# Per-operand load semaphores in the expert FFN pass, with a uniform last-tile mask in routing, a dropped constant and small tidying

A Trainium2 kernel in raw Bass, reviewed for correctness before it was run.

## The reference

~~~python
import numpy as np
import jax
import jax.numpy as jnp
def _softmax(x, axis=-1):
    return jax.nn.softmax(x, axis=axis)
def _gelu(x):
    return jax.nn.gelu(x, approximate=True)
def _silu(x):
    return jax.nn.silu(x)
def _sigmoid(x):
    return jax.nn.sigmoid(x)
def _layernorm(x, axis=-1, eps=1e-05):
    m = jnp.mean(x, axis=axis, keepdims=True)
    v = jnp.var(x, axis=axis, keepdims=True)
    return (x - m) / jnp.sqrt(v + eps)
def _scatter_add(tgt, idx, src, axis=0):
    return tgt.at[idx].add(src)
def _segment_sum(src, seg, n):
    return jax.ops.segment_sum(src, seg, n)
kernel_name = 'mk_gnn_ffn_d1_gnn_r8_18bf41'
def setup_inputs(seed: int=0):
    np.random.seed(seed)
    _w = jnp.asarray
    def _rec_inputs():
        import jax
        import jax.numpy as jnp
        _gk = jax.random.key(seed)
        x = -0.0003713 + 1 * jax.random.normal(jax.random.fold_in(_gk, 1), (6250, 256), jnp.float32)
        src = jax.random.randint(jax.random.fold_in(_gk, 2), (200000,), 0, 6250, jnp.int32)
        dst = jax.random.randint(jax.random.fold_in(_gk, 3), (200000,), 0, 6250, jnp.int32)
        _o = jnp.argsort(dst, stable=True)
        src = src[_o]
        dst = dst[_o]
        edge_type_64 = jax.random.randint(jax.random.fold_in(_gk, 12), (200000,), 0, 64, jnp.int32)
        return (x, src, dst, edge_type_64)
    x, src, dst, edge_type_64 = _rec_inputs()
    def _L0_gnn_setup():
        import jax, jax.numpy as jnp
        import numpy as np
        N_NODES = 6250
        N_EDGES = 62500
        IN_DIM = 256
        HID = 64
        HEADS = 4
        N_REL = 64
        key = jax.random.key(seed)
        ks = jax.random.split(key, 16)
        s = 0.02
        return {'node_features': jax.random.normal(ks[0], (N_NODES, IN_DIM), jnp.float32), 'edge_index': jax.random.randint(ks[1], (2, N_EDGES), 0, N_NODES, jnp.int32), 'edge_relations': jax.random.randint(ks[2], (N_EDGES,), 0, N_REL, jnp.int32), 'query_emb': jax.random.normal(ks[3], (IN_DIM,), jnp.float32), 'Wq': jax.random.normal(ks[4], (IN_DIM, HID * HEADS), jnp.float32) * s, 'bq': jnp.zeros((HID * HEADS,), jnp.float32), 'Wk': jax.random.normal(ks[5], (IN_DIM, HID * HEADS), jnp.float32) * s, 'bk': jnp.zeros((HID * HEADS,), jnp.float32), 'Wv': jax.random.normal(ks[6], (IN_DIM, HID * HEADS), jnp.float32) * s, 'bv': jnp.zeros((HID * HEADS,), jnp.float32), 'rel_w': jax.random.normal(ks[7], (N_REL, HID), jnp.float32) * s, 'Wo': jax.random.normal(ks[8], (HID * HEADS, IN_DIM), jnp.float32) * s, 'bo': jnp.zeros((IN_DIM,), jnp.float32), 'gamma': jnp.ones((IN_DIM,), jnp.float32), 'beta': jnp.zeros((IN_DIM,), jnp.float32)}
    _L0_gnn_all = _L0_gnn_setup()
    _L0_gnn_in = {k: v for k, v in _L0_gnn_all.items() if k in ('query_emb', 'Wq', 'bq', 'Wk', 'bk', 'Wv', 'bv', 'rel_w', 'Wo', 'bo', 'gamma', 'beta')}
    del _L0_gnn_all
    def _L0_ffn_setup():
        import jax, jax.numpy as jnp
        import numpy as np
        TOP_K = 2
        LN_EPS = 1e-05
        key = jax.random.key(seed)
        ks = jax.random.split(key, 8)
        B, S, D, E, H = (16, 1024, 256, 8, 1024)
        x = jax.random.normal(ks[0], (B, S, D), dtype=jnp.float32)
        Wr = jax.random.normal(ks[1], (D, E), dtype=jnp.float32) * 0.1
        br = jnp.zeros((E,), dtype=jnp.float32)
        ln_g = jnp.ones((E, D), dtype=jnp.float32)
        ln_b = jnp.zeros((E, D), dtype=jnp.float32)
        W1 = jax.random.normal(ks[2], (E, D, H), dtype=jnp.float32) * (1.0 / np.sqrt(D))
        b1 = jnp.zeros((E, H), dtype=jnp.float32)
        W2 = jax.random.normal(ks[3], (E, H, D), dtype=jnp.float32) * (1.0 / np.sqrt(H))
        b2 = jnp.zeros((E, D), dtype=jnp.float32)
        return {'x': x, 'Wr': Wr, 'br': br, 'ln_g': ln_g, 'ln_b': ln_b, 'W1': W1, 'b1': b1, 'W2': W2, 'b2': b2}
    _L0_ffn_all = _L0_ffn_setup()
    _L0_ffn_in = {k: v for k, v in _L0_ffn_all.items() if k in ('Wr', 'br', 'ln_g', 'ln_b', 'W1', 'b1', 'W2', 'b2')}
    del _L0_ffn_all
    return {'x': x, 'src': src, 'dst': dst, 'edge_type_64': edge_type_64, 'L0_gnn_query_emb': _L0_gnn_in['query_emb'], 'L0_gnn_Wq': _L0_gnn_in['Wq'], 'L0_gnn_bq': _L0_gnn_in['bq'], 'L0_gnn_Wk': _L0_gnn_in['Wk'], 'L0_gnn_bk': _L0_gnn_in['bk'], 'L0_gnn_Wv': _L0_gnn_in['Wv'], 'L0_gnn_bv': _L0_gnn_in['bv'], 'L0_gnn_rel_w': _L0_gnn_in['rel_w'], 'L0_gnn_Wo': _L0_gnn_in['Wo'], 'L0_gnn_bo': _L0_gnn_in['bo'], 'L0_gnn_gamma': _L0_gnn_in['gamma'], 'L0_gnn_beta': _L0_gnn_in['beta'], 'L0_ffn_Wr': _L0_ffn_in['Wr'], 'L0_ffn_br': _L0_ffn_in['br'], 'L0_ffn_ln_g': _L0_ffn_in['ln_g'], 'L0_ffn_ln_b': _L0_ffn_in['ln_b'], 'L0_ffn_W1': _L0_ffn_in['W1'], 'L0_ffn_b1': _L0_ffn_in['b1'], 'L0_ffn_W2': _L0_ffn_in['W2'], 'L0_ffn_b2': _L0_ffn_in['b2']}
def reference(x, src, dst, edge_type_64, L0_gnn_query_emb, L0_gnn_Wq, L0_gnn_bq, L0_gnn_Wk, L0_gnn_bk, L0_gnn_Wv, L0_gnn_bv, L0_gnn_rel_w, L0_gnn_Wo, L0_gnn_bo, L0_gnn_gamma, L0_gnn_beta, L0_ffn_Wr, L0_ffn_br, L0_ffn_ln_g, L0_ffn_ln_b, L0_ffn_W1, L0_ffn_b1, L0_ffn_W2, L0_ffn_b2):
    import jax
    import jax.numpy as jnp
    def _L0_gnn_ref(node_features, edge_index, edge_relations, query_emb, Wq, bq, Wk, bk, Wv, bv, rel_w, Wo, bo, gamma, beta):
        import jax, jax.numpy as jnp
        import numpy as np
        N_NODES = 6250
        N_EDGES = 62500
        IN_DIM = 256
        HID = 64
        HEADS = 4
        N_REL = 64
        N = node_features.shape[0]
        D = rel_w.shape[1]
        H = Wq.shape[1] // D
        enh = node_features + 0.1 * query_emb[None, :]
        Q = (enh @ Wq + bq).reshape(N, H, D)
        K = (enh @ Wk + bk).reshape(N, H, D)
        V = (enh @ Wv + bv).reshape(N, H, D)
        src, dst = (edge_index[0], edge_index[1])
        rel = rel_w[edge_relations]
        mod_k = K[src] + 0.2 * rel[:, None, :]
        scores = jnp.einsum('ehd,ehd->eh', Q[dst], mod_k) / D ** 0.5
        seg_max = jax.ops.segment_max(scores, dst, num_segments=N)
        ex = jnp.exp(scores - seg_max[dst])
        denom = jax.ops.segment_sum(ex, dst, num_segments=N)
        w = ex / denom[dst]
        agg = jax.ops.segment_sum(w[:, :, None] * V[src], dst, num_segments=N)
        deg = jax.ops.segment_sum(jnp.ones((src.shape[0],), jnp.float32), dst, num_segments=N)
        msgs = jnp.where(deg[:, None, None] > 0, agg, V)
        out = msgs.reshape(N, H * D) @ Wo + bo
        x = out + node_features
        mu = jnp.mean(x, axis=-1, keepdims=True)
        var = jnp.var(x, axis=-1, keepdims=True)
        return (x - mu) / jnp.sqrt(var + 1e-05) * gamma + beta
    def _L0_ffn_ref(x, Wr, br, ln_g, ln_b, W1, b1, W2, b2):
        import jax, jax.numpy as jnp
        import numpy as np
        TOP_K = 2
        LN_EPS = 1e-05
        B, S, D = x.shape
        N = B * S
        xt = x.reshape(N, D)
        logits = xt @ Wr + br
        probs = jax.nn.softmax(logits, axis=-1)
        top_p, top_idx = jax.lax.top_k(probs, TOP_K)
        weights = top_p / top_p.sum(axis=-1, keepdims=True)
        mu = xt.mean(axis=-1, keepdims=True)
        var = ((xt - mu) ** 2).mean(axis=-1, keepdims=True)
        xn = (xt - mu) * jax.lax.rsqrt(var + LN_EPS)
        xe = xn[None, :, :] * ln_g[:, None, :] + ln_b[:, None, :]
        h = jax.nn.gelu(jnp.einsum('end,edh->enh', xe, W1) + b1[:, None, :], approximate=False)
        y = jnp.einsum('enh,ehd->end', h, W2) + b2[:, None, :]
        y_tok = jnp.transpose(y, (1, 0, 2))
        sel = jnp.take_along_axis(y_tok, top_idx[:, :, None], axis=1)
        out = (weights[:, :, None] * sel).sum(axis=1)
        return out.reshape(B, S, D)
    edge_index = jnp.stack([src, dst])
    x = x + _L0_gnn_ref(_layernorm(x, axis=-1), edge_index, edge_type_64, L0_gnn_query_emb, L0_gnn_Wq, L0_gnn_bq, L0_gnn_Wk, L0_gnn_bk, L0_gnn_Wv, L0_gnn_bv, L0_gnn_rel_w, L0_gnn_Wo, L0_gnn_bo, L0_gnn_gamma, L0_gnn_beta)
    x = x + _L0_ffn_ref(_layernorm(x, axis=-1)[None], L0_ffn_Wr, L0_ffn_br, L0_ffn_ln_g, L0_ffn_ln_b, L0_ffn_W1, L0_ffn_b1, L0_ffn_W2, L0_ffn_b2)[0]
    return x
_drawn_inputs = setup_inputs
def setup_inputs(seed=0):
    import zlib
    import numpy as np
    out = dict(_drawn_inputs(seed))
    spreads = {'L0_gnn_bq': (0.0, 0.8),
     'L0_gnn_bk': (0.0, 2.0),
     'L0_gnn_bv': (0.0, 0.298),
     'L0_gnn_bo': (0.0, 0.1),
     'L0_gnn_gamma': (1.0, 0.2),
     'L0_gnn_beta': (0.0, 0.1),
     'L0_ffn_br': (0.0, 0.1),
     'L0_ffn_ln_g': (1.0, 0.2),
     'L0_ffn_ln_b': (0.0, 0.307),
     'L0_ffn_b1': (0.0, 0.302),
     'L0_ffn_b2': (0.0, 0.1)}
    factors = {'L0_gnn_query_emb': 4.971,
     'L0_gnn_Wq': 8.0,
     'L0_gnn_Wk': 8.0,
     'L0_gnn_Wv': 3.039,
     'L0_gnn_rel_w': 51.329}
    for name, (base, spread) in spreads.items():
        noise = np.random.default_rng([zlib.crc32(name.encode()), seed]).standard_normal(out[name].shape)
        drawn = base * np.exp(spread * noise) if base else spread * noise
        out[name] = jnp.asarray(drawn.astype(out[name].dtype))
    for name, factor in factors.items():
        out[name] = (out[name] * factor).astype(out[name].dtype)
    return out
~~~

## The kernel before

This version passed the check below.

Parts that the change does not touch are left out, as marked.

~~~python
from contextlib import ExitStack
import numpy as np
import concourse.bass as bass
from concourse import mybir
from concourse.alu_op_type import AluOpType as ALU
ACT = mybir.ActivationFunctionType
AX = mybir.AxisListType
F32 = mybir.dt.float32
F32R = mybir.dt.float32r
BF16 = mybir.dt.bfloat16
I32 = mybir.dt.int32
U32 = mybir.dt.uint32
P = 128
N, D = 6250, 256
H, HD = 4, 64
DC = D // P
E = 200000
NREL = 64
W = P // H
TG = 6
G = TG * P
NG = -(-E // G)
GH = G // 2
CW = HD + 1
KVW = D + H * CW
GE = 125
GS = E // GE
NT = -(-N // P)
LAST = N - P
QW = N + W + 22
AR = 50 * P
RN = 7
NX, FF = 8, 1024
FC = FF // P
BT = 256
CAP = N + BT + 22
NB = (2 * N - NX) // BT + NX
BPE = -(-N // BT)
EPS = 1e-5
BIG = 2.0 ** 100
FLOOR = -1e28
SCALE = HD ** -0.5
class Tile:
    def __init__(self, t, slot, rnd, live, first):
        self.t, self.slot, self.rnd, self.live, self.first = t, slot, rnd, live, first
def pipeline(eng, n, lo, hi, unroll, warm, step):
    def at(s_static, r, k, base):
        def T(off):
# ... lines 49 to 60 left out
    for s in range(warm + loops * unroll, n + hi):
        step(at(s, None, 0, 0))
def hold(eng, sem, value):
    eng.wait_ge(sem, value)
    eng.nop(nofuse=True)
def lay_constants():
    p = np.arange(P)
    q = np.arange(P)
    ident = np.eye(P, dtype=np.float32)
    first = (((q % W) == 0)[None, :] & ((p // W)[:, None] == (q // W)[None, :])).astype(np.float32)
    pen = np.zeros((P, P), np.float32)
    for r in range(W + 2):
        pen[NREL + r] = np.where((q % W) == r, 0.0, -BIG)
    match = np.zeros((P, 1), np.float32)
    match[:NREL, 0] = np.arange(NREL)
    match[NREL:NREL + W + 1, 0] = np.arange(W + 1)
    match[NREL + W + 1, 0] = -1
    inwin = (p % W).astype(np.float32)[:, None]
    isfirst = ((p % W) == 0).astype(np.float32)[:, None]
    before = (p[:, None] < q[None, :]).astype(np.float32)
    parts = dict(ident=ident, first=first, pen=pen, before=before, ones=np.ones((P, P), np.float32),
                 match=match, inwin=inwin, isfirst=isfirst,
                 eps=np.full((P, 1), EPS, np.float32),
                 iota8=np.tile(np.arange(NX, dtype=np.float32), (P, 1)),
                 rank8=np.tile(NX - np.arange(NX, dtype=np.float32), (P, 1)),
                 restart=np.tile((np.arange(NX * RN) % RN > 0).astype(np.float32), (P, 1)),
                 cap8=np.tile(np.arange(NX, dtype=np.float32) * CAP, (P, 1)),
                 lastrows=(p >= P - (N - (NT - 1) * P)).astype(np.float32)[:, None],
                 fills=np.tile(np.arange(BPE, dtype=np.float32) * BT, (P, 1)),
                 nospare=np.zeros((P, 2), np.float32),
                 spare=np.where((p < P - (N - (NT - 1) * P))[:, None], NX * CAP + p[:, None] + [0, P],
                                0).astype(np.float32),
                 steps=np.tile(np.arange(NB, dtype=np.float32), (P, 1)))
    at, cols = {}, 0
    for name, a in parts.items():
        at[name] = (cols, cols + a.shape[1])
        cols += a.shape[1]
    return np.concatenate(list(parts.values()), 1), at
CONSTS, CAT = lay_constants()
def edge_pass(nc, ctx, cst, QT, kv_dram, src_dram, featx_dram, feat_t_dram, agg_dram, bases, flag, penc, relT):
    def sb(name, shape, dt=F32):
        return ctx.enter_context(nc.sbuf_tensor(name, shape, dt))
    def sem(name):
        return ctx.enter_context(nc.semaphore(name))
    R = 4
    NR = NREL + W + 2
# ... lines 107 to 119 left out
    psK = ctx.enter_context(nc.psum_tensor("psK", [P, 2, 512], F32))
    psD = ctx.enter_context(nc.psum_tensor("psD", [P, 2, 512], F32))
    psP = ctx.enter_context(nc.psum_tensor("psP", [P, 2, 512], F32))
    psA = ctx.enter_context(nc.psum_tensor("psA", [P, 512], F32))
    psX = ctx.enter_context(nc.psum_tensor("psX", [P, 512], F32))
    MX, MC, MM, NM, AL = (slice(i, i + 1) for i in range(5))
# ... lines 126 to 147 left out
    LO, HI, WARM = -1, 2, 6
    with nc.Block() as blk:
# ... lines 150 to 242 left out
        def _(dve):
# ... lines 244 to 251 left out
            def step(T):
# ... lines 253 to 256 left out
                if a.live:
# ... lines 258 to 262 left out
                    dve.tensor_scalar(carry[a.slot][:, :], cst("first"), flag[:, bass.ds(a.t, 1)], None,
                                      ALU.mult).then_inc(s_carry, 1)
                    dve.wait_ge(s_rows[a.slot], (a.rnd + 1) * 32)
                    if a.first >= R:
                        dve.wait_ge(s_d, a.t - (R - 1))
# ... lines 268 to 279 left out
                if c.live:
                    dve.wait_ge(s_cas, c.t + 1)
                    if c.first >= R:
                        dve.wait_ge(s_out[c.slot], c.rnd * (16 * H))
                    dve.tensor_tensor(acc[c.slot][:, :], psA[:, 0:CW], carried[c.slot][:, :],
                                      ALU.add).then_inc(s_acc, 1)
# ... lines 286 to 297 left out
        def _(pe):
            pe.wait_ge(s_init, 3)
            halves = [slice(a * P // DC, (a + 1) * P // DC) for a in range(DC)]
            def step(T):
                g, a = T(0), T(-1)
                def k_turned(j):
                    half, third = j % 2, j // 2
                    if a.first >= 1 or j >= 2:
                        pe.wait_ge(s_kTa if half else s_kTv, a.t * 2 + third)
                    for t in range(3):
                        mm = pe.transpose(psK[:, half, t * P:(t + 1) * P],
                                          kv[a.slot][:, third * 3 + t, half * P:(half + 1) * P], ident)
                    mm.then_inc(s_pk, 1)
                if a.live:
                    pe.wait_ge(s_kv[a.slot], (a.rnd + 1) * (16 * TG))
                    k_turned(0)
                    k_turned(1)
# ... lines 315 to 373 left out
def prepare(nc, ctx, cst, io, dram, QT, bases, flag, penc, relT, unfit):
    def sb(name, shape, dt=F32):
        return ctx.enter_context(nc.sbuf_tensor(name, shape, dt))
    def sem(name):
        return ctx.enter_context(nc.semaphore(name))
    R = 4
# ... lines 380 to 407 left out
    psT = ctx.enter_context(nc.psum_tensor("p_psT", [P, 512], F32))
    psKV = [ctx.enter_context(nc.psum_tensor(f"p_psKV{i}", [P, 512], F32)) for i in range(2)]
    psQ = [ctx.enter_context(nc.psum_tensor(f"p_psQ{i}", [P, 512], F32)) for i in range(2)]
    psQT = ctx.enter_context(nc.psum_tensor("p_psQT", [P, 512], F32))
# ... lines 412 to 433 left out
    NSRC = NG * G
    with nc.Block() as blk:
        @blk.sync
        def _(sp):
            for a in range(DC):
                rowsl = slice(a * P, (a + 1) * P)
                sp.dma_start(wkv[:, a, 0:D], io["Wk"][rowsl, :]).then_inc(s_w, 16)
                sp.dma_start(wkv[:, a, D:2 * D], io["Wv"][rowsl, :]).then_inc(s_w, 16)
                sp.dma_start(wq[:, a, :], io["Wq"][rowsl, :]).then_inc(s_w, 16)
            for j, name in enumerate(("bq", "bk", "bv", "bo")):
                sp.dma_start(bias[:, j, :], io[name].rearrange("(a d) -> a d", a=1).to_broadcast([P, D])
                             ).then_inc(s_w, 16)
            sp.dma_start(qe[:, :], io["query"].rearrange("(a d) -> a d", a=1).to_broadcast([P, D])
                         ).then_inc(s_w, 16)
            for b in range(2):
                sp.dma_start(relraw[:, b * HD:(b + 1) * HD], io["rel"]).then_inc(s_w, 16)
            with nc.allow_non_contiguous_dma("the first edge's node of each group"):
                sp.dma_start(bases[0:1, :], io["dst"].rearrange("(a e) -> a e", a=1)[:, 0:E:G]).then_inc(s_w, 16)
            def step(T):
                g = T(0)
# ... lines 454 to 471 left out
        def _(pool):
            for c, (g0, n) in enumerate(chunks):
                whole = min(n, full - g0)
                for j, name in enumerate(("dst", "etype")):
                    if whole < n:
                        pool.memset(edge[c][j][:, :], 0 if j else 1000000).then_inc(s_zero, 1)
                        pool.wait_ge(s_zero, 1 + j)
                    pool.dma_start(edge[c][j][0:whole, :],
# ... lines 480 to 506 left out
            def step(T):
                g = T(0)
                pool.wait_ge(s_ln, g.t * 3 + 2)
                if g.first >= R:
                    pool.wait_ge(s_st[g.slot], g.rnd * 32)
                pool.tensor_tensor(xnb[g.slot][:, :], xn[g.slot][:, :], bias[:, 3, :], ALU.add).then_inc(s_xb, 1)
            pool.wait_ge(s_w, 16 * 14)
            pipeline(pool, NT, 0, 0, R, R, step)
        @blk.scalar
# ... lines 516 to 532 left out
        def _(dve):
            count = [0]
            def link(ins):
                count[0] += 1
                ins.then_inc(s_set, 1)
                dve.wait_ge(s_set, count[0])
            dve.memset(QT[:, :, N:QW], 0.0)
            for i in range(R):
                dve.memset(kvrow[i][:, :], 1.0)
            link(dve.memset(misfit[:, :], 0.0))
            for c, (g0, n) in enumerate(chunks):
                dve.wait_ge(s_e[c], 16 * (4 if g0 + n > full else 2))
                link(dve.tensor_copy(epos[0:n, :], edge[c][0][0:n, :]))
                link(dve.tensor_scalar(epos2[0:n, :], epos[0:n, :], epos[0:n, 0:1], float(W),
# ... lines 547 to 552 left out
                link(dve.tensor_copy(feat[c][1][0:n, :].rearrange("g (t p) -> g t p", t=TG),
                                     edge[c][1][0:n, :].rearrange("g (p t) -> g t p", t=TG)))
            dve.wait_ge(s_w, 16 * 14)
            link(dve.tensor_scalar(qe01[:, :], qe[:, :], 0.1, None, ALU.mult))
            link(dve.tensor_copy(basef[0:1, :], bases[0:1, :]))
# ... lines 558 to 574 left out
            def step(T):
                g, f, c = T(0), T(1), T(4)
                if g.live:
                    dve.wait_ge(s_x[g.slot], (g.rnd + 1) * 16)
                    dve.bn_stats(stat[g.slot][:, 0:6], xin[g.slot][:, :]).then_inc(s_bn, 1)
                if f.live:
# ... lines 581 to 583 left out
                if c.live:
                    dve.wait_ge(s_mm, c.t + 1)
                    if c.first >= R:
                        dve.wait_ge(s_st[c.slot], c.rnd * 32)
                    kvr, pkv = kvrow[c.slot], psKV[c.slot % 2]
                    dve.tensor_tensor(kvr[:, 0:D], pkv[:, 0:D], bias[:, 1, :], ALU.add).then_inc(s_ev, 1)
# ... lines 590 to 614 left out
        def _(pe):
            pe.wait_ge(s_w, 16 * 14)
            pe.transpose(psQT[:, 0:NREL], relraw[:, :], ident[0:NREL, 0:NREL]).then_inc(s_pb, 1)
            pe.wait_ge(s_set, 3 + 6 * len(chunks))
            pe.matmul(psT[:, 0:NG], cst("ones")[0:1, :], basef[0:1, :], start=True, stop=True).then_inc(s_pb, 1)
            pe.wait_ge(s_set, 3 + 6 * len(chunks) + 4)
            pe.matmul(psKV[0][0:1, 0:1], misfits[:, 0:1], cst("ones")[:, 0:1], start=True, stop=True
# ... lines 622 to 657 left out
def any_order_pass(nc, ctx, cst, io, dram, QT):
    def sb(name, shape, dt=F32):
        return ctx.enter_context(nc.sbuf_tensor(name, shape, dt))
# ... lines 661 to 684 left out
    psB = ctx.enter_context(nc.psum_tensor("g_psB", [P, 512], F32))
    psS = ctx.enter_context(nc.psum_tensor("g_psS", [P, 512], F32))
# ... lines 687 to 689 left out
    with ExitStack() as c:
        laid, stored = c.enter_context(nc.semaphore("g_laid")), c.enter_context(nc.semaphore("g_stored"))
# ... lines 692 to 704 left out
    with ExitStack() as c:
        turned, copied, stored = counters = [c.enter_context(nc.semaphore(f"g_q{n}")) for n in
# ... lines 707 to 727 left out
    with ExitStack() as c:
        loaded, gathered, stepped, weighed, summed, written = counters = [
            c.enter_context(nc.semaphore(f"g_{n}")) for n in
# ... lines 731 to 809 left out
CHAINS = dict(A=4, B=3, C=5, D=4, E=3, R=14, S=12)
def after_edges(nc, ctx, cst, io, dram, x1, slots, gap, rows, ints):
    def sb(name, shape, dt=F32):
        return ctx.enter_context(nc.sbuf_tensor(name, shape, dt))
    def sem(name):
        return ctx.enter_context(nc.semaphore(name))
    R = B = RN
# ... lines 817 to 857 left out
    psM = ctx.enter_context(nc.psum_tensor("n_psM", [P, 512], F32))
    psO = ctx.enter_context(nc.psum_tensor("n_psO", [P, 512], F32))
    psH = ctx.enter_context(nc.psum_tensor("n_psH", [P, 512], F32))
    psL = ctx.enter_context(nc.psum_tensor("n_psL", [P, 512], F32))
    psR = ctx.enter_context(nc.psum_tensor("n_psR", [P, 512], F32))
    ident = cst("ident")
    heads = lambda a: a.rearrange("p (h c) -> p h c", h=H)
    wide = lambda a: a.unsqueeze(2).to_broadcast([P, H, HD])
    s_w = sem("ns_w")
    s_in = [sem(f"ns_in{i}") for i in range(R)]
    s_sc = [sem(f"ns_sc{i}") for i in range(R)]
    s_tail = sem("ns_tail")
    s_z = sem("ns_z")
    s_pool = sem("ns_pool")
    s_c = {k: sem(f"ns_{k}") for k in CHAINS}
    s_sd = [sem(f"ns_sd{j}") for j in range(3)]
    s_mT = sem("ns_mT")
    s_hT = sem("ns_hT")
    s_x2 = sem("ns_x2")
    s_pm = sem("ns_pm")
    s_po = sem("ns_po")
    s_ph = sem("ns_ph")
    s_pl = sem("ns_pl")
    s_pr = sem("ns_pr")
    s_end = sem("ns_end")
    LAG = dict(A=0, M=1, B=2, C=3, D=4, L=5, E=6, R=7, S=8)
    SCAT = 6 + LAG["S"] + 1
    def wait(eng, sem_, value):
        eng.wait_ge(sem_, value)
    def chain(dve, name, count, ops):
        assert len(ops) == CHAINS[name], (name, len(ops))
        for k, op in enumerate(ops):
            alone = isinstance(op, tuple)
            if k:
                (hold if alone else wait)(dve, s_c[name], count + k)
            (op[0] if alone else op)().then_inc(s_c[name], 1)
            yield
    with nc.Block() as blk:
        @blk.sync
        def _(sp):
            for a in range(DC):
                sp.dma_start(wo[:, a, :], io["Wo"][a * P:(a + 1) * P, :]).then_inc(s_w, 16)
                sp.dma_start(wr[:, a, :], io["Wr"][a * P:(a + 1) * P, :]).then_inc(s_w, 16)
            for j, name in enumerate(("gamma", "beta")):
                sp.dma_start(vec[:, j, :], io[name].rearrange("(a d) -> a d", a=1).to_broadcast([P, D])
                             ).then_inc(s_w, 16)
            sp.dma_start(br[:, :], io["br"].rearrange("(a d) -> a d", a=1).to_broadcast([P, NX])).then_inc(s_w, 16)
            def step(T):
                g = T(0)
                r0 = bass.ds(node_rows(g.t), P)
                if g.first >= R:
                    hold(sp, s_c["C"], (g.t - (R - 1)) * CHAINS["C"])
                sp.dma_start(agg[g.slot][:, :], dram["agg"][r0].rearrange("n h c -> n (h c)")
                             ).then_inc(s_in[g.slot], 16)
# ... lines 912 to 925 left out
        def _(pool):
            pool.wait_ge(s_w, 16 * 7)
            def step(T):
                g = T(0)
# ... lines 930 to 939 left out
                if o.live:
                    pool.wait_ge(s_c["S"], (o.rnd + 1) * CHAINS["S"])
                    hold(pool, s_x2, o.t + 1)
                    for k in range(2):
# ... lines 944 to 949 left out
        def _(act):
            act.preload_act_table(ACT.Sqrt)
            def step(T):
                def sqrt(j, g, name, steps):
                    act.wait_ge(s_c[name], g.t * CHAINS[name] + steps)
                    act.activation(st[g.slot][:, j, 8:9], st[g.slot][:, j, 7:8], ACT.Sqrt, bias=cst("eps")
                                   ).then_inc(s_sd[j], 1)
# ... lines 957 to 963 left out
                if o.live:
                    act.wait_ge(s_c["E"], (o.t + 1) * CHAINS["E"])
                    if o.first >= R:
                        act.wait_ge(s_sc[o.slot], o.rnd * 32)
                    act.copy(x2[o.slot][:, :], x2all[:, bass.ds(o.t, 1), :].rearrange("p a d -> p (a d)")
                             ).then_inc(s_x2, 1)
# ... lines 970 to 974 left out
        def _(dve):
            dve.memset(zero[:, :], 0.0).then_inc(s_z, 1)
            dve.tensor_copy(run[:, :], cst("cap8")).then_inc(s_z, 1)
            dve.wait_ge(s_z, 2)
            dve.wait_ge(s_w, 16 * 7)
            whole = lambda a, t: a[:, bass.ds(t, 1), :].rearrange("p a d -> p (a d)")
            def after(sem_, value, op):
                def lay():
                    dve.wait_ge(sem_, value)
                    return op()
                return lay
# ... lines 986 to 1019 left out
            def second(g):
                i = g.slot
                return normed(1, g, h2[i][:, :], whole(x1, g.t)) + stats(2, i, h2[i][:, :])
            def third(g):
                return normed(2, g, whole(x2all, g.t), h2[g.slot][:, :]) + [
# ... lines 1025 to 1027 left out
            by_tile = lambda a: a.rearrange("p e t -> p t e")
            def chosen(g):
                end = isinstance(g.t, int) and g.t == NT - 1
                lg = logit[:, bass.ds(g.t - (B - 1), B), :]
                now = bass.ds(g.t - (B - 1), B)
                bc = lambda a: a.unsqueeze(2).to_broadcast([P, B, NX])
                rank = cst("rank8").unsqueeze(1).to_broadcast([P, B, NX])
                def best(k, src):
                    return [after(s_c["E"], (g.t + 1) * CHAINS["E"],
                                  lambda: dve.tensor_reduce(top[:, 2 * k, :], src, AX.X, ALU.max)),
                            lambda: dve.tensor_tensor(eq[:, k, :, :], src, bc(top[:, 2 * k, :]), ALU.is_equal),
                            lambda: dve.tensor_tensor(key[:, k, :, :], eq[:, k, :, :], rank, ALU.mult),
                            lambda: dve.tensor_reduce(top[:, 2 * k + 1, :], key[:, k, :, :], AX.X, ALU.max),
                            lambda: dve.tensor_tensor(hot[:, k, :, :], key[:, k, :, :], bc(top[:, 2 * k + 1, :]),
                                                      ALU.is_equal)]
                kept = cst("lastrows") if end else 1.0
                tiles = hot[:, :, B - 1:B, :] if end else hot[:, :, 0:1, :]
                return best(0, lg) + [
                    lambda: dve.scalar_tensor_tensor(out=key[:, 2, :, :], in0=hot[:, 0, :, :], scalar=-BIG, in1=lg,
                                                     op0=ALU.mult, op1=ALU.add)
                ] + best(1, key[:, 2, :, :]) + [
                    lambda: dve.tensor_tensor(gap[:, now], top[:, 2, :], top[:, 0, :], ALU.subtract),
                    lambda: dve.tensor_scalar(tiles, tiles, kept, None, ALU.mult),
                    lambda: dve.tensor_tensor(by_tile(both[:, :, :]), hot[:, 0, :, :], hot[:, 1, :, :], ALU.add)]
            def placed(g):
                end = isinstance(g.t, int) and g.t == NT - 1
                now = bass.ds(g.t - (B - 1), B)
                def free_slots():
                    for sc in s_sc:
                        if g.first >= B:
                            dve.wait_ge(sc, g.rnd * 32)
                    return dve.tensor_copy(slot[:, :, :], at[:, :, :])
                return [
                    after(s_pr, g.rnd + 1, lambda: dve.tensor_copy(tot[:, 0, :], psR[:, NX * B:2 * NX * B])),
                    lambda: dve.tensor_tensor_scan(tot[:, 1, :], cst("restart"), tot[:, 0, :], 0.0, ALU.mult, ALU.add),
                    lambda: dve.tensor_tensor(tot[:, 2, :], tot[:, 1, :], tot[:, 0, :], ALU.subtract),
# ... lines 1064 to 1066 left out
                    lambda: dve.tensor_tensor(run[:, :], run[:, :],
                                              tot[:, 1, :].rearrange("p (e t) -> p e t", t=B)[:, :, B - 1], ALU.add),
                    lambda: dve.tensor_tensor(cand[:, 0, :, :], by_tile(pos[:, :, :]), hot[:, 0, :, :], ALU.mult),
                    lambda: dve.tensor_tensor(cand[:, 1, :, :], by_tile(pos[:, :, :]), hot[:, 1, :, :], ALU.mult),
                    lambda: dve.tensor_reduce(at[:, :, :], cand[:, :, :, :], AX.X, ALU.add),
# ... lines 1072 to 1091 left out
            def link(ins):
                c[0] += 1
                ins.then_inc(s_end, 1)
                dve.wait_ge(s_end, c[0])
            dve.wait_ge(s_c["S"], NT // B * CHAINS["S"])
            link(dve.tensor_tensor(bl[:, 3, :], run[:, :], cst("cap8"), ALU.subtract))
            link(dve.tensor_copy(ints[0:1, 0:NX], bl[0:1, 3, :]))
# ... lines 1099 to 1125 left out
        def _(pe):
            pe.wait_ge(s_w, 16 * 7)
            def step(T):
                a, d, g = T(LAG["M"]), T(LAG["L"]), T(LAG["R"])
                if a.live:
                    pe.wait_ge(s_c["A"], (a.t + 1) * CHAINS["A"])
                    if a.first >= 1:
                        pe.wait_ge(s_mT, a.t)
# ... lines 1134 to 1136 left out
                if d.live:
                    pe.wait_ge(s_c["D"], d.t * CHAINS["D"] + 2)
                    if d.first >= 1:
                        pe.wait_ge(s_hT, d.t)
# ... lines 1141 to 1143 left out
                if a.live:
                    pe.wait_ge(s_mT, a.t + 1)
                    if a.first >= 1:
                        pe.wait_ge(s_c["B"], (a.t - 1) * CHAINS["B"] + 1)
                    for b in range(DC):
                        mm = pe.matmul(psO[:, 0:D], msgT[a.slot][:, b, :], wo[:, b, :], start=b == 0, stop=b == DC - 1)
                    mm.then_inc(s_po, 1)
                if d.live:
                    pe.wait_ge(s_hT, d.t + 1)
                    if d.first >= 1:
                        pe.wait_ge(s_c["E"], d.t * CHAINS["E"])
                    for b in range(DC):
                        mm = pe.matmul(psL[:, 0:NX], h2T[d.slot][:, b, :], wr[:, b, :], start=b == 0, stop=b == DC - 1)
                    mm.then_inc(s_pl, 1)
                if g.live and g.slot == B - 1:
                    pe.wait_ge(s_c["R"], (g.rnd + 1) * CHAINS["R"])
                    chosen = both[:, :, :].rearrange("p e t -> p (e t)")
                    pe.matmul(psR[:, 0:NX * B], cst("before"), chosen, start=True, stop=True)
                    pe.matmul(psR[:, NX * B:2 * NX * B], cst("ones"), chosen, start=True, stop=True).then_inc(s_pr, 1)
            pipeline(pe, NT, 0, LAG["R"], R, 2 * R, step)
def experts(nc, ctx, cst, io, dram, rows):
    def sb(name, shape, dt=F32):
        return ctx.enter_context(nc.sbuf_tensor(name, shape, dt))
    def sem(name):
        return ctx.enter_context(nc.semaphore(name))
    R = 3
    A = BT // P
    xs = [sb(f"f_xs{i}", [P, A, D]) for i in range(R)]
    xT = [sb(f"f_xT{i}", [P, DC, BT]) for i in range(R)]
    w1 = [sb(f"f_w1{i}", [P, DC, FF]) for i in range(R)]
    w2 = [sb(f"f_w2{i}", [P, FC, D]) for i in range(R)]
    y = [sb(f"f_y{i}", [P, A, D]) for i in range(R)]
    hT = sb("f_hT", [P, FC, BT])
    lnraw = sb("f_lnraw", [2 * NX, D])
    ln = sb("f_ln", [P, DC, 2 * NX])
    b1raw = sb("f_b1raw", [NX * FC, P])
    b1 = sb("f_b1", [P, NX * FC])
    b2 = sb("f_b2", [P, NX * D])
    psT = ctx.enter_context(nc.psum_tensor("f_psT", [P, 512], F32))
    psH = ctx.enter_context(nc.psum_tensor("f_psH", [P, 4, 512], F32))
    psY = ctx.enter_context(nc.psum_tensor("f_psY", [P, A, 512], F32))
    ident = cst("ident")
    s_c = sem("fs_c")
    s_cp = sem("fs_cp")
    s_cv = sem("fs_cv")
    s_w = [sem(f"fs_w{i}") for i in range(R)]
    s_y = [sem(f"fs_y{i}") for i in range(R)]
    s_t = sem("fs_t")
    s_xT = sem("fs_xT")
    s_h = sem("fs_h")
    s_g = sem("fs_g")
    s_p = sem("fs_p")
    s_e = sem("fs_e")
    with nc.Block() as blk:
        @blk.sync
        def _(sp):
            sp.dma_start(lnraw[0:NX, :], io["ln_g"]).then_inc(s_c, 16)
            sp.dma_start(lnraw[NX:2 * NX, :], io["ln_b"]).then_inc(s_c, 16)
            sp.dma_start(b1raw[:, :], io["b1"].rearrange("e (c p) -> (e c) p", p=P)).then_inc(s_c, 16)
            sp.dma_start(b2[:, :], io["b2"].rearrange("(a e) d -> a (e d)", a=1).to_broadcast([P, NX * D])
                         ).then_inc(s_c, 16)
            def step(T):
                g = T(0)
                if g.live:
                    e = sp.value_load(rows[0:1, bass.ds(g.t, 1)], min_val=0, max_val=NX - 1)
                    r0 = sp.value_load(rows[0:1, bass.ds(g.t + NB, 1)], min_val=0, max_val=NX * CAP + BT)
                    if g.first >= R:
                        hold(sp, s_p, g.t * A - A * (R - 1))
                    sp.dma_start(xs[g.slot][:, :, :], dram["xs"][bass.ds(r0, BT), :].rearrange(
                        "(a p) c -> p a c", p=P)).then_inc(s_w[g.slot], 16)
                    sp.dma_start(w1[g.slot][:, :, :], io["W1"][bass.ds(e, 1)].rearrange(
                        "e (a p) f -> p (e a) f", p=P)).then_inc(s_w[g.slot], 16)
                    sp.dma_start(w2[g.slot][:, :, :], io["W2"][bass.ds(e, 1)].rearrange(
                        "e (c p) d -> p (e c) d", p=P)).then_inc(s_w[g.slot], 16)
                o = T(2)
                if o.live:
                    hold(sp, s_e, o.t * A + A)
                    sp.dma_start(dram["ys"][bass.ds(o.t * BT, BT), :].rearrange("(a p) c -> p a c", p=P), y[o.slot][:, :, :]
                                 ).then_inc(s_y[o.slot], 16)
            pipeline(sp, NB, 0, 2, R, 5, step)
            for i in range(R):
                sp.wait_ge(s_y[i], 16 * len(range(i, NB, R)))
        @blk.scalar
        def _(act):
            act.preload_act_table(ACT.Gelu)
            act.wait_ge(s_cv, 2)
            def step(T):
                g = T(0)
                e = act.value_load(rows[0:1, bass.ds(g.t, 1)], min_val=0, max_val=NX - 1)
                for c in range(FC):
                    act.wait_ge(s_h, g.t * FC + c + 1)
                    if c == 0 and g.first >= 1:
                        act.wait_ge(s_p, g.t * A)
                    act.activation(hT[:, c, :], psH[:, c % 4, 0:BT], ACT.Gelu,
                                   bias=b1[:, bass.ds(e * FC + c, 1)]).then_inc(s_g, 1)
            pipeline(act, NB, 0, 0, R, 5, step)
        @blk.vector
        def _(dve):
# ... lines 1242 to 1244 left out
            dve.wait_ge(s_cv, 2)
            dve.wait_ge(s_c, 64)
            def step(T):
                g = T(0)
                if g.live:
# ... lines 1250 to 1253 left out
                    for a in range(DC):
                        dve.tensor_scalar(xT[g.slot][:, a, :], psT[:, a * BT:(a + 1) * BT],
                                          ln[:, a, bass.ds(e, 1)], ln[:, a, bass.ds(e + NX, 1)],
                                          ALU.mult, ALU.add).then_inc(s_xT, 1)
                c = T(1)
                if c.live:
                    e1 = dve.value_load(rows[0:1, bass.ds(c.t, 1)], min_val=0, max_val=NX - 1)
                    if c.first >= R:
                        dve.wait_ge(s_y[c.slot], c.rnd * 16)
                    for a in range(A):
                        dve.wait_ge(s_p, c.t * A + a + 1)
                        dve.tensor_tensor(y[c.slot][:, a, :], psY[:, a, 0:D], b2[:, bass.ds(e1 * D, D)], ALU.add
                                          ).then_inc(s_e, 1)
            pipeline(dve, NB, 0, 1, R, 5, step)
        @blk.tensor
        def _(pe):
            pe.wait_ge(s_c, 64)
            for a in range(DC):
                mm = pe.transpose(psT[:, a * 2 * NX:(a + 1) * 2 * NX], lnraw[:, a * P:(a + 1) * P],
                                  ident[0:2 * NX, 0:2 * NX])
            mm.then_inc(s_cp, 1)
            pe.transpose(psY[:, 0, 0:NX * FC], b1raw[:, :], ident[0:NX * FC, 0:NX * FC]).then_inc(s_cp, 1)
            pe.wait_ge(s_cv, 2)
            def step(T):
                g = T(0)
                if g.live:
                    pe.wait_ge(s_w[g.slot], (g.rnd + 1) * 48)
                    if g.first >= 1:
                        pe.wait_ge(s_xT, g.t * DC)
                    for a in range(DC):
                        for t in range(A):
                            mm = pe.transpose(psT[:, a * BT + t * P:a * BT + (t + 1) * P],
                                              xs[g.slot][:, t, a * P:(a + 1) * P], ident)
                    mm.then_inc(s_t, 1)
                c = T(1)
                if c.live:
                    for t in range(A):
                        if c.first >= 1:
                            pe.wait_ge(s_e, c.t * A - A + t + 1)
                        for f in range(FC):
                            if t == 0:
                                pe.wait_ge(s_g, c.t * FC + f + 1)
                            mm = pe.matmul(psY[:, t, 0:D], hT[:, f, t * P:(t + 1) * P], w2[c.slot][:, f, :],
                                           start=f == 0, stop=f == FC - 1)
                        mm.then_inc(s_p, 1)
                if g.live:
                    pe.wait_ge(s_xT, g.t * DC + DC)
                    for f in range(FC):
                        if g.first >= 1 or f >= 4:
                            pe.wait_ge(s_g, g.t * FC + f - 3)
                        for a in range(DC):
                            mm = pe.matmul(psH[:, f % 4, 0:BT], w1[g.slot][:, a, f * P:(f + 1) * P],
                                           xT[g.slot][:, a, :], start=a == 0, stop=a == DC - 1)
                        mm.then_inc(s_h, 1)
            pipeline(pe, NB, 0, 1, R, 5, step)
def combine(nc, ctx, cst, dram, out, x1, slots, gap):
    def sb(name, shape, dt=F32):
        return ctx.enter_context(nc.sbuf_tensor(name, shape, dt))
    def sem(name):
        return ctx.enter_context(nc.semaphore(name))
    R = 3
    idx = [sb(f"c_idx{i}", [P, 2], I32) for i in range(R)]
# ... lines 1316 to 1328 left out
    with nc.Block() as blk:
# ... lines 1330 to 1333 left out
        def _(dve):
# ... lines 1335 to 1338 left out
            dve.wait_ge(s_s, 2)
            dve.tensor_tensor(wb[:, :], wa[:, :], ex[:, :], ALU.mult).then_inc(s_s, 1)
            dve.wait_ge(s_s, 3)
            def step(T):
                g = T(0)
                if g.live:
                    if g.first >= R:
                        dve.wait_ge(s_y[g.slot], g.rnd * 32)
                    dve.tensor_copy(idx[g.slot][:, :], slots[:, :, bass.ds(g.t, 1)].rearrange("p k a -> p (k a)")
                                    ).then_inc(s_i, 1)
                c = T(2)
                if c.live:
                    i = c.slot
                    dve.wait_ge(s_y[i], (c.rnd + 1) * 32)
                    dve.scalar_tensor_tensor(out=one[i][:, :], in0=yy[i][:, 0, :], scalar=wa[:, bass.ds(c.t, 1)],
                                             in1=x1[:, bass.ds(c.t, 1), :].rearrange("p a d -> p (a d)"), op0=ALU.mult, op1=ALU.add).then_inc(s_v, 1)
                    dve.wait_ge(s_v, c.t * 2 + 1)
                    if c.first >= R:
                        dve.wait_ge(s_o[i], c.rnd * 16)
                    dve.scalar_tensor_tensor(out=two[i][:, :], in0=yy[i][:, 1, :], scalar=wb[:, bass.ds(c.t, 1)],
                                             in1=one[i][:, :], op0=ALU.mult, op1=ALU.add).then_inc(s_v, 1)
            pipeline(dve, NT, 0, 2, R, 6, step)
        @blk.gpsimd
        def _(pool):
            def step(T):
                g = T(0)
                if g.first >= R:
                    hold(pool, s_v, g.t * 2 - 2 * (R - 1))
                hold(pool, s_i, g.t + 1)
                for k in range(2):
                    pool.indirect_dma_start(out=yy[g.slot][:, k, :], out_offset=None, in_=dram["ys"][:, :],
                                            in_offset=bass.IndirectOffsetOnAxis(ap=idx[g.slot][:, k:k + 1], axis=0)
                                            ).then_inc(s_y[g.slot], 16)
            pipeline(pool, NT, 0, 0, R, 6, step)
        @blk.sync
        def _(sp):
            def step(T):
                o = T(2)
                if o.live:
                    hold(sp, s_v, o.t * 2 + 2)
                    lo, r = own_rows(o.t)
                    sp.dma_start(out[r, :], two[o.slot][lo:P, :]
# ... lines 1381 to 1384 left out
def build(nc, io, out):
    dram = {name: nc.dram_tensor(f"d_{name}", shape, dt, kind="Internal").ap() for name, shape, dt in (
# ... lines 1387 to 1390 left out
    with ExitStack() as whole:
        def sb(name, shape, dt=F32):
            return whole.enter_context(nc.sbuf_tensor(name, shape, dt))
# ... lines 1394 to 1399 left out
        loaded = whole.enter_context(nc.semaphore("loaded"))
# ... lines 1401 to 1407 left out
        with ExitStack() as ctx:
            def sb1(name, shape, dt=F32):
                return ctx.enter_context(nc.sbuf_tensor(name, shape, dt))
            QT = sb1("QT", [P, DC, QW])
# ... lines 1412 to 1430 left out
INPUTS = dict(x="x", src="src", dst="dst", etype="edge_type_64", query="L0_gnn_query_emb", Wq="L0_gnn_Wq",
# ... lines 1432 to 1435 left out
def kernel(**inputs):
# ... lines 1437 to 1444 left out
    io = {name[3:]: nc.dram_tensor(name, a.shape, _mybir.dt.from_np(a.dtype), kind="ExternalInput").ap()
          for name, a in arrays.items()}
    out = nc.dram_tensor("out_0", (N, D), F32, kind="ExternalOutput").ap()
# ... lines 1448 to 1451 left out
~~~

## The change

The expert pass loads three operands per block: token rows, W1 and W2. Each now gets its own per-slot semaphore, so TensorE can begin the row transposes before the weights land and waits for each weight just before the matmuls that use it. The routing step always scales the last tile of a group, by ones or by the last-rows mask, so looped and final groups issue the same instruction form. An unused constant and a one-line wait helper are removed, and some long lines are rewrapped.

~~~diff
--- before.py
+++ after.py
@@ -80,9 +80,8 @@
     before = (p[:, None] < q[None, :]).astype(np.float32)
     parts = dict(ident=ident, first=first, pen=pen, before=before, ones=np.ones((P, P), np.float32),
                  match=match, inwin=inwin, isfirst=isfirst,
                  eps=np.full((P, 1), EPS, np.float32),
-                 iota8=np.tile(np.arange(NX, dtype=np.float32), (P, 1)),
                  rank8=np.tile(NX - np.arange(NX, dtype=np.float32), (P, 1)),
                  restart=np.tile((np.arange(NX * RN) % RN > 0).astype(np.float32), (P, 1)),
                  cap8=np.tile(np.arange(NX, dtype=np.float32) * CAP, (P, 1)),
                  lastrows=(p >= P - (N - (NT - 1) * P)).astype(np.float32)[:, None],
@@ -881,16 +880,16 @@
     s_pr = sem("ns_pr")
     s_end = sem("ns_end")
     LAG = dict(A=0, M=1, B=2, C=3, D=4, L=5, E=6, R=7, S=8)
     SCAT = 6 + LAG["S"] + 1
-    def wait(eng, sem_, value):
-        eng.wait_ge(sem_, value)
     def chain(dve, name, count, ops):
         assert len(ops) == CHAINS[name], (name, len(ops))
         for k, op in enumerate(ops):
             alone = isinstance(op, tuple)
-            if k:
-                (hold if alone else wait)(dve, s_c[name], count + k)
+            if k and alone:
+                hold(dve, s_c[name], count + k)
+            elif k:
+                dve.wait_ge(s_c[name], count + k)
             (op[0] if alone else op)().then_inc(s_c[name], 1)
             yield
     with nc.Block() as blk:
         @blk.sync
@@ -1039,10 +1038,10 @@
                             lambda: dve.tensor_tensor(key[:, k, :, :], eq[:, k, :, :], rank, ALU.mult),
                             lambda: dve.tensor_reduce(top[:, 2 * k + 1, :], key[:, k, :, :], AX.X, ALU.max),
                             lambda: dve.tensor_tensor(hot[:, k, :, :], key[:, k, :, :], bc(top[:, 2 * k + 1, :]),
                                                       ALU.is_equal)]
-                kept = cst("lastrows") if end else 1.0
-                tiles = hot[:, :, B - 1:B, :] if end else hot[:, :, 0:1, :]
+                kept = cst("lastrows") if end else cst("ones")[:, 0:1]
+                tiles = hot[:, :, B - 1:B, :]
                 return best(0, lg) + [
                     lambda: dve.scalar_tensor_tensor(out=key[:, 2, :, :], in0=hot[:, 0, :, :], scalar=-BIG, in1=lg,
                                                      op0=ALU.mult, op1=ALU.add)
                 ] + best(1, key[:, 2, :, :]) + [
@@ -1185,9 +1184,11 @@
     ident = cst("ident")
     s_c = sem("fs_c")
     s_cp = sem("fs_cp")
     s_cv = sem("fs_cv")
-    s_w = [sem(f"fs_w{i}") for i in range(R)]
+    s_r = [sem(f"fs_r{i}") for i in range(R)]
+    s_w1 = [sem(f"fs_w1{i}") for i in range(R)]
+    s_w2 = [sem(f"fs_w2{i}") for i in range(R)]
     s_y = [sem(f"fs_y{i}") for i in range(R)]
     s_t = sem("fs_t")
     s_xT = sem("fs_xT")
     s_h = sem("fs_h")
@@ -1209,18 +1210,18 @@
                     r0 = sp.value_load(rows[0:1, bass.ds(g.t + NB, 1)], min_val=0, max_val=NX * CAP + BT)
                     if g.first >= R:
                         hold(sp, s_p, g.t * A - A * (R - 1))
                     sp.dma_start(xs[g.slot][:, :, :], dram["xs"][bass.ds(r0, BT), :].rearrange(
-                        "(a p) c -> p a c", p=P)).then_inc(s_w[g.slot], 16)
+                        "(a p) c -> p a c", p=P)).then_inc(s_r[g.slot], 16)
                     sp.dma_start(w1[g.slot][:, :, :], io["W1"][bass.ds(e, 1)].rearrange(
-                        "e (a p) f -> p (e a) f", p=P)).then_inc(s_w[g.slot], 16)
+                        "e (a p) f -> p (e a) f", p=P)).then_inc(s_w1[g.slot], 16)
                     sp.dma_start(w2[g.slot][:, :, :], io["W2"][bass.ds(e, 1)].rearrange(
-                        "e (c p) d -> p (e c) d", p=P)).then_inc(s_w[g.slot], 16)
+                        "e (c p) d -> p (e c) d", p=P)).then_inc(s_w2[g.slot], 16)
                 o = T(2)
                 if o.live:
                     hold(sp, s_e, o.t * A + A)
-                    sp.dma_start(dram["ys"][bass.ds(o.t * BT, BT), :].rearrange("(a p) c -> p a c", p=P), y[o.slot][:, :, :]
-                                 ).then_inc(s_y[o.slot], 16)
+                    sp.dma_start(dram["ys"][bass.ds(o.t * BT, BT), :].rearrange("(a p) c -> p a c", p=P),
+                                 y[o.slot][:, :, :]).then_inc(s_y[o.slot], 16)
             pipeline(sp, NB, 0, 2, R, 5, step)
             for i in range(R):
                 sp.wait_ge(s_y[i], 16 * len(range(i, NB, R)))
         @blk.scalar
@@ -1276,9 +1277,9 @@
             pe.wait_ge(s_cv, 2)
             def step(T):
                 g = T(0)
                 if g.live:
-                    pe.wait_ge(s_w[g.slot], (g.rnd + 1) * 48)
+                    pe.wait_ge(s_r[g.slot], (g.rnd + 1) * 16)
                     if g.first >= 1:
                         pe.wait_ge(s_xT, g.t * DC)
                     for a in range(DC):
                         for t in range(A):
@@ -1286,8 +1287,9 @@
                                               xs[g.slot][:, t, a * P:(a + 1) * P], ident)
                     mm.then_inc(s_t, 1)
                 c = T(1)
                 if c.live:
+                    pe.wait_ge(s_w2[c.slot], (c.rnd + 1) * 16)
                     for t in range(A):
                         if c.first >= 1:
                             pe.wait_ge(s_e, c.t * A - A + t + 1)
                         for f in range(FC):
@@ -1296,8 +1298,9 @@
                             mm = pe.matmul(psY[:, t, 0:D], hT[:, f, t * P:(t + 1) * P], w2[c.slot][:, f, :],
                                            start=f == 0, stop=f == FC - 1)
                         mm.then_inc(s_p, 1)
                 if g.live:
+                    pe.wait_ge(s_w1[g.slot], (g.rnd + 1) * 16)
                     pe.wait_ge(s_xT, g.t * DC + DC)
                     for f in range(FC):
                         if g.first >= 1 or f >= 4:
                             pe.wait_ge(s_g, g.t * FC + f - 3)
@@ -1350,9 +1353,10 @@
                 if c.live:
                     i = c.slot
                     dve.wait_ge(s_y[i], (c.rnd + 1) * 32)
                     dve.scalar_tensor_tensor(out=one[i][:, :], in0=yy[i][:, 0, :], scalar=wa[:, bass.ds(c.t, 1)],
-                                             in1=x1[:, bass.ds(c.t, 1), :].rearrange("p a d -> p (a d)"), op0=ALU.mult, op1=ALU.add).then_inc(s_v, 1)
+                                             in1=x1[:, bass.ds(c.t, 1), :].rearrange("p a d -> p (a d)"),
+                                             op0=ALU.mult, op1=ALU.add).then_inc(s_v, 1)
                     dve.wait_ge(s_v, c.t * 2 + 1)
                     if c.first >= R:
                         dve.wait_ge(s_o[i], c.rnd * 16)
                     dve.scalar_tensor_tensor(out=two[i][:, :], in0=yy[i][:, 1, :], scalar=wb[:, bass.ds(c.t, 1)],
~~~

## The check

The check is the build for the chip, then a run in the instruction-level simulator with its race detector on. The run must end, and the outputs must be finite and agree with the reference within bounds. The ways it can end:

A. it passes
B. a data race: two accesses to the same memory (SBUF, PSUM or DRAM) that nothing orders, a PSUM bank conflict among them
C. a semaphore race: a wait that different increments can meet, or an increment or clear that is not ordered with a wait and can change what the wait sees
D. deadlock or hang: instructions wait on each other for ever, whether the build finds the cycle, the simulator stops, or the run times out
E. NaN or inf turns up in an output or on the way
F. wrong values: finite, but they differ from the reference by more than the check allows
G. a read of memory that was never written or still holds another tile's data, or an access out of bounds
H. the build refuses the kernel: no space, an operand or instruction that the hardware rules do not allow, or a check of the builder such as low-precision accumulation
I. the chip stops the program with an error

## The review, before the run

**Split semaphores in `experts`, highest risk.** Each slot has one writer per semaphore on SP: `xs` increments `s_r`, `w1` increments `s_w1`, `w2` increments `s_w2`. Each adds 16 per tile, so tile t in round t//3 needs `(rnd + 1) * 16`, and that is what all three waits ask for.

- `xs` is read only by the transposes, which come after `pe.wait_ge(s_r[g.slot], ...)`.
- `w2[c.slot]` is read only in the psY matmuls. They follow `pe.wait_ge(s_w2[c.slot], (c.rnd + 1) * 16)` with the same `c = T(1)`.
- `w1[g.slot]` is read only in the psH matmuls, after `pe.wait_ge(s_w1[g.slot], ...)`.
- `c.rnd` at offset 1 is already relied on by VectorE in `s_y[c.slot], c.rnd * 16`, so the pipeline helper supports it.

**Slot reuse.** SP refills for tile t after `hold(sp, s_p, g.t * A - A * (R - 1))`. With A=2 and R=3 the value is 2(t-2), which is reached when psY of tile t-3 is complete. On PE, tile t-3 runs its transposes and psH in step t-3 and its psY in step t-2. All three operands are therefore consumed by then.

PE also passed the three waits of tile t-3 before that `s_p` increment. The next increment on any of these semaphores therefore cannot be confused with the previous wait. Only one DMA per semaphore is in flight, where three shared one before.

**Ordering lost by waiting less.** The row DMA is issued after the same SP hold as the weight DMAs, so `s_r` carries the same history that the joint wait did. psT reuse still has `s_xT >= g.t * DC`. psY reuse still has `s_e`, and psH reuse still has `s_g`. In the code shown, no other engine reads `w1` or `w2`.

**Deadlock.** SP issues all three loads of tile t without waiting between them. PE's `s_w2` wait in step s concerns tile s-1, issued one SP step earlier. Its `s_w1` wait concerns tile s, already issued with `s_r`. No new cycle appears.

**End of pass.** NB = 12492//256 + 8 = 56. PE waits for all 56 row and W1 loads in the `g` branch and all 56 W2 loads in the `c` branch, including the drain step s=56. No load is left unobserved at block exit. The largest count is 19·16 = 304.

**Semaphore budget and waits.** Six more semaphores are opened in a context of roughly two dozen. The new names `fs_r*`, `fs_w1*` and `fs_w2*` clash with none visible. PE now has up to three consecutive waits before a matmul. `free_slots` already places seven before one VectorE copy.

**Routing mask.** Outside the last group, `tiles` is now `hot[:, :, B-1:B, :]` times `cst("ones")[:, 0:1]`, an exact identity. The final group already used this slice with a `[P,1]` pointer scalar, so shape and operand form are proven. NT = 49 = 7·7, so the last tile falls in slot B-1. The op stays inside the chain, between writing `hot` and forming `both`, and its count is unchanged.

**Chain helper.** `hold` for tuple operations and `dve.wait_ge` otherwise issue the same instructions as before. The rewrapped `dma_start` and `scalar_tensor_tensor` calls are unchanged in content.

**Constant removal.** Dropping `iota8` shifts later columns by eight, but `CAT` is recomputed from the same dictionary. All the data is fp32, so alignment holds.

**Least trusted place.** Code not shown, such as the block-table computation at the end of `after_edges`, might still ask for `iota8`, call `wait` or name `s_w` in `experts`. That would stop the build at once. No visible line does so: expert choice uses `rank8`, and positions use `cap8`. A small second doubt is register use for one more computed wait value in PE's loop.

Chances: A 93%, B 1.5%, C 1%, D 1%, E 0.3%, F 0.7%, G 0.5%, H 1.8%, I 0.2%.

Forecast: A

## The result

The version passed the check.

## Which parts matter

Each of these was run through the same check:

- the change without its part at lines 885 to 892 (from `def wait(eng, sem_, value):`) of the kernel before: passed the check

## Why

**Arrival of each operand.** In `experts`, SP issues the three loads of a tile back to back. Each now raises its own slot's semaphore by 16, and PE waits for `(rnd + 1) * 16` before the first use of each operand:

- The transposes of `xs` follow `pe.wait_ge(s_r[g.slot], (g.rnd + 1) * 16)`.
- The `psH` matmuls that read `w1` follow `pe.wait_ge(s_w1[g.slot], (g.rnd + 1) * 16)`.
- The `psY` matmuls that read `w2` follow `pe.wait_ge(s_w2[c.slot], (c.rnd + 1) * 16)`, with the same `c` that indexes `w2[c.slot]`.

Two slips nearby would have broken this (neither was run). The first keeps one `s_w` and waits for a third of the old 48, so that the transposes start early. Any of three loads in flight could supply those 16 increments, and the wait would not name the row load. The second writes `g` in place of `c` in the `s_w2` wait. `c` trails `g` by one tile, so the step that consumes tile 0's `w2` would wait for tile 1's load, and the drain step s=56 would wait for 304 on slot 2's semaphore, whose 18 tiles raise it only to 288.

**Reuse of the slots.** The hold before a refill is `hold(sp, s_p, g.t * A - A * (R - 1))`. With A = 2 and R = 3 that is 2(t − 2), which counts the `psY` results of tiles 0 to t − 3. Tile t − 3 is the previous owner of tile t's slot.

PE runs a tile's transposes and `psH` matmuls before its `psY` matmuls, so this one count releases `xs`, `w1` and `w2` together. It also shows that PE has passed all three of that tile's waits, so at most one load is in flight on each semaphore. Subtracting `A * R` instead would stop the count at tile t − 4, so that this hold alone would no longer cover the slot's previous owner (not run).

**No cycle.** In SP's step for tile t the refill hold comes first, then the loads, then `hold(sp, s_e, o.t * A + A)`. The refill hold asks for `psY` results up to tile t − 3, which PE finishes in its step for tile t − 2. The last hold asks for the output of tile t − 2, which VectorE forms from the `psY` results of PE's step for tile t − 1. The new waits that PE passes up to those two points therefore concern loads of tiles up to t − 2 and up to t − 1, which SP issued in earlier steps.

**Counts at the end.** NB = 12492 // 256 + 8 = 56. The busiest slot gets 19 tiles, so its final value is 304. PE waits for every row load and every W1 load through `g`, and for every W2 load through `c`.

**Routing mask.** Outside the last group, `tiles` is now `hot[:, :, B-1:B, :]`, multiplied in place by `cst("ones")[:, 0:1]`, which leaves fp32 values as they are. The operation keeps its place in the chain, between the writes of `hot` and the addition into `both`, and the chain waits between consecutive operations. Scaling by `lastrows` in the looped groups would have dropped valid tokens there (not run).

**Tidying.** `CAT` is recomputed from the parts, so removing `iota8` moves every later column consistently. The build shows that no line it runs still asks for `iota8`, the `wait` helper or the old `s_w` in `experts`. Leaving the `chain` rewrite out also passed, so that rewrite neither rescues nor harms the version. In either form, before each operation after the first, it emits a `hold` for tuples and a plain `wait_ge` otherwise.

**Not settled.** The semaphore split, the mask and the constant removal were not run separately. Whether the split saves any time is not shown.

## On a chip

The pass does not show that the earlier transposes save time on a chip; nothing shown measures it. The new waits do fit what the Trainium skill's page "DMA: Bandwidth & Descriptors" says of hardware, that only the full 16 means the data has landed and that each in-flight slot should have its own semaphore. In `experts` each slot of each of the three operands now has its own semaphore, and the new waits ask for multiples of 16.

## The review in hindsight

The forecast of A was right. The deciding step was to check the release of the slots against all three operands: "On PE, tile t-3 runs its transposes and psH in step t-3 and its psY in step t-2. All three operands are therefore consumed by then." From this the review also drew that an increment for the next tile cannot meet the previous tile's wait. The release closes the data race on reuse, and the second point closes the semaphore race.

It checked that the `w2` wait uses the same `c` as the read, the likeliest place for a slip.

Its least trusted place, a leftover use of `iota8`, `wait` or `s_w` in lines left out, could not be settled from the lines shown; the build raised no objection. Its reading that the `chain` rewrite issues the same instructions agrees with the run that left the rewrite out and also passed. No real flaw stands out.

## What to carry to other kernels

When one load semaphore is split into one per operand, check that each wait uses the tile index of the instruction that reads the operand, above all where a pipelined engine handles two tiles in one step. Then check that the refill hold comes after the last reader of every operand in the slot, and that each semaphore whose wait is meant for one load has only one load in flight. The Trainium skill's page "DMA: Bandwidth & Descriptors" gives the reason for the last check: increments from two transfers on one semaphore can together satisfy a wait meant for one.
